# A change to a kernel

A Trainium2 kernel in raw Bass. Each change is traced through the code before it is run; then its result is given, and at the end why.

## The inputs

From the reference program:

~~~python
kernel_name = 'mk_xattn_ffn_d1_seqx_r8_f5f931'
~~~

The reference program's inputs, by name, type and shape:

~~~text
x: float32 [4, 512, 128]
ctx_1024: float32 [4, 77, 128]
L0_xattn_w_q: float32 [128, 128]
L0_xattn_b_q: float32 [128]
L0_xattn_w_kv: float32 [128, 256]
L0_xattn_b_kv: float32 [256]
L0_xattn_w_out: float32 [128, 128]
L0_xattn_b_out: float32 [128]
L0_ffn_gate_w: float32 [8, 128]
L0_ffn_gate_b: float32 [8]
L0_ffn_w1: float32 [8, 128, 176]
L0_ffn_b1: float32 [8, 176]
L0_ffn_w3: float32 [8, 128, 176]
L0_ffn_b3: float32 [8, 176]
L0_ffn_w2: float32 [8, 176, 128]
L0_ffn_b2: float32 [8, 128]
L0_ffn_sw1: float32 [128, 176]
L0_ffn_sb1: float32 [176]
L0_ffn_sw3: float32 [128, 176]
L0_ffn_sb3: float32 [176]
L0_ffn_sw2: float32 [176, 128]
L0_ffn_sb2: float32 [128]
~~~

## The kernel

This version passes the check below. Parts that the changes do not touch are left out, as marked.

~~~python
from contextlib import ExitStack
import concourse.bass as bass
from concourse import mybir
from concourse.alu_op_type import AluOpType as ALU
B, S, D, Z = 4, 512, 128, 77
HEADS, HD = 16, 8
E, HID = 8, 176
P = 128
NT = S // P
HZ = HEADS * Z
NZC = -(-HZ // P)
HZP = NZC * P
HALF = HZ // 2
QUART = HZ // 4
VC = HD + 1
VW_W = HEADS * VC
WIN_HEADS = 11
NFC = -(-(E + 1) * HID // P)
NEC = E * HID // P
FP = NFC * P
BANK = 512
EPS = 1e-5
MASK = 1e12
GW = 96
REP = 3 * Z
CHUNKS = list(range(NEC, NFC)) + list(range(NEC))
assert NEC * P == E * HID
C_ID, C_HM, C_TRI, C_ZM, C_LT = 0, P, P + HEADS, P + HEADS + Z, P + HEADS + Z + NZC * HEADS
C_END = C_LT + E * E
V_BQ, V_BK, V_BV, V_B1, V_B3 = 0, 1, 2, 3, 3 + NFC
V_BO = V_B3 + NFC
V_GB = V_BO + D
V_END = V_GB + E
def build(nc, x, ctx_t, ctx_rep, w_q, w_kv, w_out, gate_wt, w1, w3, w2, b2, vecs, consts, sel_rows, out):
    f32, f32r = mybir.dt.float32, mybir.dt.float32r
    ACT = mybir.ActivationFunctionType
    AX = mybir.AxisListType.X
    st = ExitStack()
    with st:
        def sb(name, cols, dt=f32):
            return st.enter_context(nc.sbuf_tensor(name, [P, cols], dt))
        def bank(name, n=1):
            return st.enter_context(nc.psum_tensor(name, [P, n * BANK], f32))
        def sem(name):
            return st.enter_context(nc.semaphore(name))
        x_all = sb("x_all", B * S)
        xb_all = sb("xb_all", B * S)
        ctx_sb = sb("ctx_sb", B * Z)
        rep_all = sb("rep_all", B * REP)
        rep_cur = sb("rep_cur", REP)
        wq_sb = sb("wq_sb", D)
        wkv_sb = sb("wkv_sb", 2 * D)
# ... lines 53 to 68 left out
        vw = sb("vw", NZC * VW_W)
        stats1, mv1, veps1, rstd1 = sb("stats1", B * NT * 6), sb("mv1", B * NT * 2), sb("veps1", B * NT), sb("rstd1", B * NT)
        stats2, mv2, veps2, rstd2 = sb("stats2", NT * 6), sb("mv2", NT * 2), sb("veps2", NT), sb("rstd2", NT)
        nmr1, nmr2 = sb("nmr1", B * NT), sb("nmr2", NT)
        mhalf = sb("mhalf", B * NT)
        spare = sb("spare", 1)
        xn1, xn2 = sb("xn1", S), sb("xn2", S)
# ... lines 76 to 91 left out
        rwt = sb("rwt", S, f32r)
        u_sb = [sb(f"u_sb{i}", S) for i in range(2)]
        p_sb = [sb(f"p_sb{i}", S) for i in range(2)]
        t_sb = [sb(f"t_sb{i}", S) for i in range(2)]
        pr_sb = [sb(f"pr_sb{i}", S) for i in range(2)]
        h_sb = [sb(f"h_sb{i}", S) for i in range(3)]
        h_hi = [sb(f"h_hi{i}", S, f32r) for i in range(3)]
        h_lo = [sb(f"h_lo{i}", S, f32r) for i in range(3)]
        y_sb = sb("y_sb", S)
# ... lines 101 to 104 left out
        ps_rb = bank("ps_rb")
# ... lines 106 to 110 left out
        rw3 = rw[:, :].rearrange("p (t n) -> p t n", t=NT)
        def tile_of(ap, t):
            return ap[:, t * P:(t + 1) * P]
        def group(g):
            return range(4 * g, min(4 * g + 4, NZC))
        def routed(n):
            return CHUNKS[n] < NEC
        NSH = NFC - NEC
        x0_in, x_in = sem("x0_in"), sem("x_in")
        attn_in, wo_in = sem("attn_in"), sem("wo_in")
        ffn_in = sem("ffn_in")
        out_done = sem("out_done")
        pads = sem("pads")
        wq_split, k_proj, k_bias, k_split = sem("wq_split"), sem("k_proj"), sem("k_bias"), sem("k_split")
        ones_ready, xb_ready = sem("ones_ready"), sem("xb_ready")
        w2_half, w_his, w_split = sem("w2_half"), sem("w_his"), sem("w_split")
        ln1_stats, ln1_mv, ln1_eps, ln1_rstd = (sem(n) for n in ("ln1_stats", "ln1_mv", "ln1_eps", "ln1_rstd"))
        ln2_stats, ln2_mv, ln2_eps, ln2_rstd = (sem(n) for n in ("ln2_stats", "ln2_mv", "ln2_eps", "ln2_rstd"))
        ln1_shift, ln2_shift = sem("ln1_shift"), sem("ln2_shift")
        xn1_ready, xn2_ready = sem("xn1_ready"), sem("xn2_ready")
        kb_ready, rep_ready = sem("kb_ready"), sem("rep_ready")
        vp_ready, vw_ready = sem("vp_ready"), sem("vw_ready")
        xt_ps_ready, xt_hi_ready, xt_lo_ready = sem("xt_ps_ready"), sem("xt_hi_ready"), sem("xt_lo_ready")
        q_ps_ready, q_hi_ready, q_lo_ready = sem("q_ps_ready"), sem("q_hi_ready"), sem("q_lo_ready")
# ... lines 135 to 144 left out
        t_ready, rb_ready, pr_ready, h_ready = sem("t_ready"), sem("rb_ready"), sem("pr_ready"), sem("h_ready")
        h_hi_ready = sem("h_hi_ready")
        h_lo_ready, down_done = sem("h_lo_ready"), sem("down_done")
        y_moved = sem("y_moved")
        N_ATTN_IN, N_FFN_IN, N_PADS = 6, 10, 13
# ... lines 150 to 157 left out
        def _(sp):
            sp.dma_start(x_all[:, 0:S], x[0, :, :]).then_inc(x0_in, 16)
            sp.dma_start(vec[:, :], vecs).then_inc(attn_in, 16)
            sp.dma_start(wkv_sb[:, :], w_kv).then_inc(attn_in, 16)
            sp.dma_start(ctx_sb[:, :], ctx_t).then_inc(attn_in, 16)
            sp.dma_start(cst[:, :], consts).then_inc(attn_in, 16)
            sp.dma_start(wq_sb[:, :], w_q).then_inc(attn_in, 16)
            sp.dma_start(rep_all[:, :], ctx_rep).then_inc(attn_in, 16)
            sp.dma_start(x_all[:, S:B * S].rearrange("p (b n) -> p b n", b=B - 1),
                         x[1:B, :, :].rearrange("b p n -> p b n")).then_inc(x_in, 16)
            sp.dma_start(wo_sb[:, :], w_out).then_inc(wo_in, 16)
            sp.dma_start(w1_sb[:, 0:(E + 1) * HID], w1).then_inc(ffn_in, 16)
            sp.dma_start(w3_sb[:, 0:(E + 1) * HID], w3).then_inc(ffn_in, 16)
            sp.dma_start(w2_sb[:, 0:FP - D], w2[:, 0:FP - D]).then_inc(ffn_in, 16)
            last = (E + 1) * HID - (NFC - 1) * P
            sp.wait_ge(pads, 5)
            sp.dma_start(w2_sb[0:last, FP - D:FP], w2[0:last, FP - D:FP]).then_inc(ffn_in, 16)
            sp.dma_start(gw_sb[:, 0:E], gate_wt).then_inc(ffn_in, 16)
            for q in range(3):
                sp.dma_start(b2_sb[32 * q:32 * q + E + 1, :], b2).then_inc(ffn_in, 16)
            for q in range(2):
                sp.dma_start(sel_sb[32 * q:32 * q + E, :], sel_rows).then_inc(ffn_in, 16)
            with sp.Fori(0, B) as b:
                sp.wait_ge(y_moved, b + 2)
                sp.dma_start(out[b, :, :], y_sb[:, :]).then_inc(out_done, 16)
            sp.wait_ge(out_done, 16 * (B + 1))
        @block.gpsimd
        def _(pool):
            pool.memset(mhalf[:, :], -0.5).then_inc(pads, 1)
            for pad in (w2_sb[:, FP - D:FP], b2_sb[:, :], sel_sb[:, :], gw_sb[:, :], w1_sb[:, (E + 1) * HID:FP],
                        w3_sb[:, (E + 1) * HID:FP], lg[0][:, HZ:HZP], lg[1][:, HZ:HZP], rw[:, :]):
                pool.memset(pad, 0.0).then_inc(pads, 1)
            pool.wait_ge(pads, 10)
            for q in range(3):
                pool.memset(rw3[:, :, 32 * q + E:32 * q + E + 1], 1.0).then_inc(pads, 1)
            def rstd_step(out_, in_):
                return pool.tensor_tensor(out_, in_, mhalf[:, 0:in_.shape[1]], ALU.pow)
            def keys(a):
                pool.wait_ge(mx_ready, 2 * NT * a + 1)
                for kb, k in ((kb_hi, k_hi), (kb_lo, k_lo)):
                    pool.tensor_tensor(kb[:, :].rearrange("p (h z) -> p h z", h=HEADS),
                                       k[:, bass.ds(a * Z, Z)].bitcast(f32).unsqueeze(1).broadcast_to([P, HEADS, Z]),
                                       cst[:, C_HM:C_HM + HEADS].unsqueeze(2).broadcast_to([P, HEADS, Z]),
                                       ALU.mult).then_inc(kb_ready, 1)
                pool.wait_ge(vw_ready, 3 * a + 1)
                pool.tensor_copy(rep_cur[:, :], rep_all[:, bass.ds(a * REP, REP)]).then_inc(rep_ready, 1)
            def weights():
                third = slice(64, 96)
                pool.wait_ge(w_his, 1)
                pool.wait_ge(xb_ready, 1)
                pool.tensor_tensor(b2_st[third, :], b2_sb[third, :], b2_st[third, :].bitcast(f32), ALU.subtract).then_inc(w_split, 1)
                pool.wait_ge(w_split, 1)
                for i, (lo, w, hi) in enumerate(((w1_lo, w1_sb, w1_hi), (w3_lo, w3_sb, w3_hi), (w2_lo, w2_sb, w2_hi))):
                    pool.wait_ge(w_his, 2 + i)
                    pool.tensor_tensor(lo[:, :], w[:, :], hi[:, :].bitcast(f32), ALU.subtract).then_inc(w_split, 1)
            def lower(f, n):
                k = f * NFC + n
                pool.wait_ge(h_hi_ready, k + 1)
                pool.wait_ge(down_done, k + 1)
                pool.tensor_tensor(h_lo[n % 3][:, :], h_sb[n % 3][:, :], h_hi[n % 3][:, :].bitcast(f32),
                                   ALU.subtract).then_inc(h_lo_ready, 1)
            def body(a, f):
                if f is None:
                    pool.wait_ge(ln1_eps, 1)
                    rstd_step(rstd1[:, 0:NT], veps1[:, 0:NT]).then_inc(ln1_rstd, 1)
                    pool.wait_ge(attn_in, 16 * N_ATTN_IN)
                    pool.wait_ge(k_split, 2)
                if a is not None:
                    keys(a)
                if f is None:
                    pool.wait_ge(ln1_eps, 2)
                    rstd_step(rstd1[:, NT:B * NT], veps1[:, NT:B * NT]).then_inc(ln1_rstd, 1)
                    pool.wait_ge(x_in, 16)
                    pool.wait_ge(x0_in, 16)
                    pool.tensor_tensor(xb_all[:, :].rearrange("p (t d) -> p t d", d=D),
                                       x_all[:, :].rearrange("p (t d) -> p t d", d=D),
                                       vec[:, V_BO:V_BO + D].unsqueeze(1).broadcast_to([P, B * NT, D]),
                                       ALU.add).then_inc(xb_ready, 1)
                    weights()
                for n in range(NFC):
                    if f is not None:
                        lower(f, n)
                    if n == 8 and a is not None:
                        pool.wait_ge(ln2_eps, a + 1)
                        rstd_step(rstd2[:, :], veps2[:, :]).then_inc(ln2_rstd, 1)
            pipeline(pool, body)
        @block.scalar
        def _(act):
            for s, credit in ((pt_moved, 1), (u_moved, 1), (y_moved, 1), (out_done, 16)):
                act.sem_inc(s, credit)
            act.wait_ge(k_proj, 1)
            act.activation(k_f[:, :], ps_t[:, 0:B * Z], ACT.Identity, bias=bk).then_inc(k_bias, 1)
            def weights(i):
                if i == 0:
                    act.wait_ge(ffn_in, 16 * N_FFN_IN)
                    act.wait_ge(pads, N_PADS)
                    act.activation(w2_sb[:, NEC * P:FP], w2_sb[:, NEC * P:FP], ACT.Copy, scale=0.5).then_inc(w2_half, 1)
                    act.activation(b2_st[:, :], b2_sb[:, :], ACT.Copy).then_inc(w_his, 1)
                if i == 2:
                    act.wait_ge(w2_half, 1)
                hi, w = ((w1_hi, w1_sb), (w3_hi, w3_sb), (w2_hi, w2_sb), (sel, sel_sb))[i]
                act.activation(hi[:, :], w[:, :], ACT.Copy).then_inc(w_his, 1)
            def normalise_1(a):
                if type(a) is int:
                    act.wait_ge(ln1_shift, 1)
                else:
                    act.wait_ge(ln1_shift, 2)
                    act.wait_ge(xt_ps_ready, a)
                for t in range(NT):
                    act.activation(tile_of(xn1, t), x_all[:, bass.ds(a * S + t * P, P)], ACT.Identity,
                                   bias=nmr1[:, bass.ds(a * NT + t, 1)], scale=rstd1[:, bass.ds(a * NT + t, 1)]).then_inc(xn1_ready, 1)
            def normalise_2(a):
                act.wait_ge(ln2_shift, a + 1)
                for t in range(NT):
                    act.activation(tile_of(xn2, t), tile_of(x1, t), ACT.Identity,
                                   bias=nmr2[:, t:t + 1], scale=rstd2[:, t:t + 1]).then_inc(xn2_ready, 1)
            def xt_upper(a):
                act.wait_ge(xt_ps_ready, a + 1)
                act.activation(xt_hi[:, :], ps_t[:, :], ACT.Copy).then_inc(xt_hi_ready, 1)
            def q_upper(a):
                act.wait_ge(q_ps_ready, a + 1)
                act.activation(q_hi[:, :], ps_m[:, :], ACT.Identity, bias=bq).then_inc(q_hi_ready, 1)
            def exps(a, half):
                t, g = divmod(half, 2)
                part = lg[t % 2][:, g * HALF:(g + 1) * HALF]
                act.wait_ge(lg_sub, a * 2 * NT + half + 2)
                act.activation(part, part, ACT.Exp).then_inc(exp_done, 1)
            def move_pt(a, t, g):
                cols = min(BANK, HZP - g * BANK)
                act.wait_ge(pt_ps_ready, a * 3 * NT + 3 * t + g + 1)
                if t >= 2 and g == 0:
                    act.wait_ge(av_ready, a * NT + t - 1)
                act.activation(pt[t % 2][:, g * BANK:g * BANK + cols], ps_t[:, 0:cols], ACT.Copy).then_inc(pt_moved, 1)
            def move_aot(a):
                act.wait_ge(aot_ps_ready, a + 1)
                act.activation(aot[:, :], ps_t[:, :], ACT.Identity, bias=bv).then_inc(aot_ready, 1)
# ... lines 294 to 303 left out
            def rwt_upper(f):
                act.wait_ge(rwt_ps_ready, f + 1)
                act.activation(rwt[:, :], ps_t[:, :], ACT.Copy).then_inc(rwt_hi_ready, 1)
# ... lines 307 to 312 left out
            def tanh_step(f, n):
                act.wait_ge(p_ready, f * NFC + n + 3)
                act.activation(t_sb[n % 2][:, :], p_sb[n % 2][:, :], ACT.Tanh, scale=0.5).then_inc(t_ready, 1)
            def upper(f, n):
                k = f * NFC + n
                act.wait_ge(h_ready, k + 1)
                act.wait_ge(down_done, k + 1)
                act.activation(h_hi[n % 3][:, :], h_sb[n % 3][:, :], ACT.Copy).then_inc(h_hi_ready, 1)
            def move_y(f):
                act.wait_ge(down_done, f * NFC + NFC + 3)
                act.wait_ge(out_done, 16 * f + 16)
                act.activation(y_sb[:, :], ps_y[:, :], ACT.Copy).then_inc(y_moved, 1)
            def body(a, f):
                at, ff = a is not None, f is not None
                if at:
                    normalise_1(a)
                if ff:
                    tanh_step(f, 0)
                if at:
                    xt_upper(a)
                for n in range(1, NFC):
                    t = n - T0
                    if ff:
                        u_step(f, n)
                    if at and n == 1:
                        q_upper(a)
                    if at and 0 <= t < NT:
                        move_pt(a, t, 0)
                    if ff:
                        upper(f, n - 1)
                    if ff and n == 2:
                        rwt_upper(f)
                    if at and 0 <= t < NT:
                        move_pt(a, t, 1)
                    if at and -1 <= t < NT - 1:
                        exps(a, 2 * t + 2)
                    if at and 0 <= t < NT:
                        move_pt(a, t, 2)
                    if at and t == NT:
                        move_aot(a)
                    if at and t == NT + 2:
                        normalise_2(a)
                    if at and n == NFC - 1:
                        move_x2(a)
                        x2_upper(a)
                    if ff:
                        tanh_step(f, n)
                    if at and -1 <= t < NT - 1:
                        exps(a, 2 * t + 3)
                    if not ff and 0 <= t < 4:
                        weights(t)
                if ff:
                    upper(f, NFC - 1)
                if at:
                    router_exp(a)
                    u_step(a, 0)
                if ff:
                    move_y(f)
            pipeline(act, body)
        @block.vector
        def _(dve):
            for s, credit in ((lg_sub, 1), (mx_ready, 1), (vw_ready, 1), (p_ready, 2), (pr_ready, 1), (down_done, 3), (h_lo_ready, 3)):
                dve.sem_inc(s, credit)
            def ln1(first, tiles):
                for t in tiles:
                    dve.bn_stats(stats1[:, 6 * t:6 * t + 6], tile_of(x_all, t)).then_inc(ln1_stats, 1)
                for t in tiles:
                    dve.wait_ge(ln1_stats, t + 1)
                    dve.bn_aggr(mv1[:, 2 * t:2 * t + 2], stats1[:, 6 * t:6 * t + 6]).then_inc(ln1_mv, 1)
                t0, t1 = tiles[0], tiles[-1] + 1
                dve.wait_ge(ln1_mv, t1)
                dve.tensor_scalar(veps1[:, t0:t1], mv1[:, 2 * t0:2 * t1].rearrange("p (t s) -> p t s", s=2)[:, :, 1], EPS, None,
                                  ALU.add).then_inc(ln1_eps, 1)
            def shift1(part, tiles):
                t0, t1 = tiles[0], tiles[-1] + 1
                dve.wait_ge(ln1_rstd, part + 1)
                dve.scalar_tensor_tensor(nmr1[:, t0:t1], mv1[:, 2 * t0:2 * t1].rearrange("p (t s) -> p t s", s=2)[:, :, 0], -1.0,
                                         rstd1[:, t0:t1], ALU.mult, ALU.mult).then_inc(ln1_shift, 1)
            def xt_lower(a):
                dve.wait_ge(xt_hi_ready, a + 1)
                dve.tensor_tensor(xt_lo[:, :], ps_t[:, :], xt_hi[:, :].bitcast(f32), ALU.subtract).then_inc(xt_lo_ready, 1)
            def q_lower(a):
                dve.wait_ge(q_hi_ready, a + 1)
                dve.scalar_tensor_tensor(q_lo[:, :], ps_m[:, :], bq, q_hi[:, :].bitcast(f32),
                                         ALU.add, ALU.subtract).then_inc(q_lo_ready, 1)
            def values(a, g):
                c0, n = group(g)[0], len(group(g))
                dve.wait_ge(vp_ready, 3 * a + g + 1)
                dve.tensor_tensor(vw4[:, c0:c0 + n, :, 0:HD],
                                  (ps_m if g == 1 else ps_t)[:, 0:n * P].rearrange("p (c h v) -> p c h v", c=n, v=HD),
                                  cst[:, C_ZM + c0 * HEADS:C_ZM + (c0 + n) * HEADS]
                                  .rearrange("p (c h) -> p c h", c=n).unsqueeze(3).broadcast_to([P, n, HEADS, HD]),
                                  ALU.mult).then_inc(vw_ready, 1)
            def logits(a, half):
                t, g = divmod(half, 2)
                k = a * 2 * NT + half
                dst = lg[t % 2][:, g * HALF:(g + 1) * HALF].rearrange("p (a h z) -> p a h z", a=2, z=Z)
                m = mx[:, g * 8:g * 8 + 8].rearrange("p (a h) -> p a h", a=2)
                src = lg_half
                dve.wait_ge(lg_ready, k + 1)
                if half >= 4:
                    dve.wait_ge(pt_ps_ready, a * 3 * NT + 3 * (t - 1))
                if t == 0:
                    for i in range(2):
                        dve.tensor_tensor(dst[:, i], src[:, i],
                                          cst[:, C_TRI:C_TRI + Z].unsqueeze(1).broadcast_to([P, 4, Z]),
                                          ALU.subtract).then_inc(lg_masked, 1)
                    src = dst
                    dve.wait_ge(lg_masked, 4 * a + 2 * g + 2)
                dve.tensor_reduce(m, src, AX, ALU.max).then_inc(mx_ready, 1)
                dve.wait_ge(mx_ready, k + 2)
                dve.tensor_tensor(dst, src, m.unsqueeze(3).broadcast_to([P, 2, 4, Z]), ALU.subtract).then_inc(lg_sub, 1)
            def normalise(a, pr):
                src = ps_m[:, 0:2 * VW_W].rearrange("p (t h v) -> p t h v", t=2, v=VC)
                rd = rden[:, :].rearrange("p (t h) -> p t h", t=2)
                dve.wait_ge(av_ready, a * NT + 2 * pr + 2)
                dve.reciprocal(rd, src[:, :, :, HD]).then_inc(rden_ready, 1)
                dve.wait_ge(rden_ready, 2 * a + pr + 1)
                dve.tensor_tensor(ao[:, 2 * pr * P:2 * (pr + 1) * P].rearrange("p (t h v) -> p t h v", t=2, v=HD),
                                  src[:, :, :, 0:HD], rd.unsqueeze(3).broadcast_to([P, 2, HEADS, HD]),
                                  ALU.mult).then_inc(ao_ready, 1)
            def residual(a):
                dve.wait_ge(proj_ready, a + 1)
                dve.wait_ge(xb_ready, 1)
                dve.tensor_tensor(x1[:, :], ps_m[:, :], xb_all[:, bass.ds(a * S, S)], ALU.add).then_inc(x1_ready, 1)
            def ln2(a):
                dve.wait_ge(x1_ready, a + 1)
                for t in range(NT):
                    dve.bn_stats(stats2[:, 6 * t:6 * t + 6], tile_of(x1, t)).then_inc(ln2_stats, 1)
                dve.wait_ge(ln2_stats, a * NT + NT)
                dve.memset(spare[:, :], 0.0)
                for t in range(NT):
                    dve.bn_aggr(mv2[:, 2 * t:2 * t + 2], stats2[:, 6 * t:6 * t + 6]).then_inc(ln2_mv, 1)
                dve.wait_ge(ln2_mv, a * NT + NT)
                dve.tensor_scalar(veps2[:, :], mv2[:, :].rearrange("p (t s) -> p t s", s=2)[:, :, 1], EPS, None,
                                  ALU.add).then_inc(ln2_eps, 1)
            def shift2(a):
                dve.wait_ge(ln2_rstd, a + 1)
                dve.scalar_tensor_tensor(nmr2[:, :], mv2[:, :].rearrange("p (t s) -> p t s", s=2)[:, :, 0], -1.0,
                                         rstd2[:, :], ALU.mult, ALU.mult).then_inc(ln2_shift, 1)
            def x2_lower(f):
                dve.wait_ge(x2_hi_ready, f + 1)
                dve.tensor_tensor(x2t_lo[:, :], x2t[:, :], x2t_hi[:, :].bitcast(f32), ALU.subtract).then_inc(x2_lo_ready, 1)
            LINKS = 11
            def link(f, i, ins):
# ... lines 458 to 463 left out
            def router_scores(f):
                scores = ps_m[:, 0:NT * GW].rearrange("p (t n) -> p t n", t=NT)[:, :, 0:E]
                dve.wait_ge(gate_ready, f + 1)
                link(f, 1, dve.tensor_reduce(gmax[:, :], scores, AX, ALU.max))
                dve.tensor_tensor(tok(ge), scores, per_token(gmax), ALU.subtract).then_inc(gsub_ready, 1)
# ... lines 469 to 475 left out
            def router_rank(f):
                gt = cgt[:, :].rearrange("p (n f) -> p n f", f=E)
                mine = tok(gbias).unsqueeze(3).broadcast_to([P, NT, E, E])
                others = tok(gbias).unsqueeze(2).broadcast_to([P, NT, E, E])
                dve.tensor_tensor(cgt[:, :].rearrange("p (t e f) -> p t e f", e=E, f=E), others, mine, ALU.is_gt)
                last = dve.tensor_tensor(ceq[:, :].rearrange("p (t e f) -> p t e f", e=E, f=E), others, mine, ALU.is_equal)
                link(f, 6, last)
                eqt = ceq[:, :].rearrange("p (t n) -> p t n", t=NT)
                link(f, 7, dve.tensor_tensor(eqt, eqt, cst[:, C_LT:C_LT + E * E].unsqueeze(1).broadcast_to([P, NT, E * E]), ALU.mult))
                link(f, 8, dve.tensor_tensor(cgt[:, :], cgt[:, :], ceq[:, :], ALU.add))
                link(f, 9, dve.tensor_reduce(rank[:, :], gt, AX, ALU.add))
                link(f, 10, dve.tensor_scalar(chosen[:, :], rank[:, :], 2.0, None, ALU.is_lt))
                link(f, 11, dve.tensor_tensor(tok(gs), tok(gs), tok(chosen), ALU.mult))
                for q in range(3):
                    last = dve.tensor_copy(rw3[:, :, 32 * q:32 * q + E], tok(gs))
                last.then_inc(rw_ready, 1)
            def rwt_lower(f):
                dve.wait_ge(rwt_hi_ready, f + 1)
                dve.tensor_tensor(rwt[32:64, :], ps_t[32:64, :], rwt[32:64, :].bitcast(f32),
                                  ALU.subtract).then_inc(rwt_ready, 1)
            def p_step(f, n):
                k, c = f * NFC + n, CHUNKS[n]
                dve.wait_ge(v_ready, k + 2)
                dve.wait_ge(u_moved, k + 2)
                if n >= 2:
                    dve.wait_ge(t_ready, k - 1)
                    if not routed(n - 2):
                        dve.wait_ge(h_ready, k - 1)
                dve.scalar_tensor_tensor(p_sb[n % 2][:, :], ps_v[:, :], vec[:, V_B3 + c:V_B3 + c + 1],
                                         u_sb[n % 2][:, :], ALU.add, ALU.mult).then_inc(p_ready, 1)
            def h_step(f, n):
                k = f * NFC + n
                gate = p_sb[n % 2]
                if routed(n):
                    e = f * NEC + n - NSH
                    dve.wait_ge(p_ready, k + 3)
                    dve.wait_ge(rb_ready, e + 1)
                    gate = pr_sb[n % 2]
                    dve.wait_ge(h_ready, k - 1)
                    dve.tensor_tensor(gate[:, :], ps_rb[:, :], p_sb[n % 2][:, :], ALU.mult).then_inc(pr_ready, 1)
                    dve.wait_ge(pr_ready, e + 2)
                dve.wait_ge(t_ready, k + 1)
                dve.wait_ge(h_lo_ready, k + 1)
                dve.scalar_tensor_tensor(h_sb[n % 3][:, :], t_sb[n % 2][:, :], 1.0, gate[:, :],
                                         ALU.add, ALU.mult).then_inc(h_ready, 1)
            def body(a, f):
                at, ff = a is not None, f is not None
                if not ff:
                    dve.wait_ge(x0_in, 16)
                    ln1(0, range(0, NT))
                    dve.wait_ge(attn_in, 16 * N_ATTN_IN)
                    dve.tensor_copy(wq_hi[:, :], wq_sb[:, :]).then_inc(wq_split, 1)
                    dve.wait_ge(wq_split, 1)
                    dve.tensor_tensor(wq_lo[:, :], wq_sb[:, :], wq_hi[:, :].bitcast(f32), ALU.subtract).then_inc(wq_split, 1)
                    dve.wait_ge(k_bias, 1)
                    dve.tensor_copy(k_hi[:, :], k_f[:, :]).then_inc(k_split, 1)
                    dve.wait_ge(k_split, 1)
                    dve.tensor_tensor(k_lo[:, :], k_f[:, :], k_hi[:, :].bitcast(f32), ALU.subtract).then_inc(k_split, 1)
                    dve.wait_ge(pads, N_PADS)
                    shift1(0, range(0, NT))
                    dve.tensor_copy(vw4[:, :, :, HD], cst[:, C_ZM:C_ZM + NZC * HEADS].rearrange("p (c h) -> p c h", c=NZC)) \
                        .then_inc(ones_ready, 1)
                if ff:
                    router_softmax(f)
                if at:
                    xt_lower(a)
                if ff:
                    h_step(f, 0)
                for n in range(1, NFC):
                    t = n - T0
                    if at and n == 1:
                        q_lower(a)
                    if ff and n == 3:
                        rwt_lower(f)
                    if ff and n == 2:
                        h_step(f, 1)
                    if at and n == 2:
                        values(a, 0)
                        values(a, 1)
                    if at and t == NT:
                        normalise(a, 1)
                    if ff and n >= 3:
                        h_step(f, n - 1)
                    if at and -1 <= t < NT - 1:
                        logits(a, 2 * t + 2)
                    if ff:
                        p_step(f, n)
                    if ff and n == 1:
                        router_rank(f)
                    if at and n == 3:
                        values(a, 2)
                    if at and -1 <= t < NT - 1:
                        logits(a, 2 * t + 3)
                    if at and t == 2:
                        normalise(a, 0)
                    if at and t == NT + 1:
                        residual(a)
                        ln2(a)
                    if at and t == NT + 2:
                        shift2(a)
                    if not ff and n == 1:
                        dve.wait_ge(x_in, 16)
                        ln1(1, range(NT, B * NT))
                    if not ff and n == 4:
                        shift1(1, range(NT, B * NT))
                if at:
                    x2_lower(a)
                if ff:
                    h_step(f, NFC - 1)
                if at:
                    router_scores(a)
                    p_step(a, 0)
            pipeline(dve, body)
        @block.tensor
        def _(pe):
            pe.sem_inc(v_ready, 1)
            def three(dst, hi, lo, mhi, mlo, start=True, stop=True):
                pe.matmul(dst, hi, mhi, start=start, stop=False)
                pe.matmul(dst, hi, mlo, start=False, stop=False)
                return pe.matmul(dst, lo, mhi, start=False, stop=stop)
            def transposes(src):
                for t in range(NT):
                    last = pe.transpose(tile_of(ps_t, t), tile_of(src, t), ident)
                return last
            pe.wait_ge(attn_in, 16 * N_ATTN_IN)
            pe.matmul(ps_t[:, 0:B * Z], wkv_sb[:, 0:D], ctx_sb[:, :], start=True, stop=True).then_inc(k_proj, 1)
            pe.wait_ge(k_bias, 1)
            def turn_x(a, f):
                pe.wait_ge(xn1_ready, a * NT + NT)
                transposes(xn1).then_inc(xt_ps_ready, 1)
            def queries(a, f):
                pe.wait_ge(xt_hi_ready, a + 1)
                pe.wait_ge(xt_lo_ready, a + 1)
                if f is None:
                    pe.wait_ge(wq_split, 2)
                else:
                    pe.wait_ge(gsub_ready, f + 1)
                three(ps_m[:, :], wq_hi[:, :], wq_lo[:, :], xt_hi[:, :], xt_lo[:, :]).then_inc(q_ps_ready, 1)
            def values(a, g, f):
                if g == 0:
                    pe.wait_ge(rep_ready, a + 1)
                    pe.wait_ge(xt_hi_ready, a + 1)
                    pe.wait_ge(xt_lo_ready, a + 1)
                elif g == 1:
                    pe.wait_ge(q_hi_ready, a + 1)
                    pe.wait_ge(q_lo_ready, a + 1)
                elif f is not None:
                    pe.wait_ge(rwt_ready, f + 1)
                else:
                    pe.wait_ge(vw_ready, 3 * a + 2)
                dst = ps_m if g == 1 else ps_t
                for c in group(g):
                    o = c * P % Z
                    last = pe.matmul(tile_of(dst, c - 4 * g), rep_cur[:, o:o + P], wkv_sb[:, D:2 * D], start=True, stop=True)
                last.then_inc(vp_ready, 1)
            def logits(a, half):
                t, g = divmod(half, 2)
                k = a * 2 * NT + half
                if half == 0:
                    pe.wait_ge(kb_ready, 2 * a + 2)
                    pe.wait_ge(q_hi_ready, a + 1)
                    pe.wait_ge(q_lo_ready, a + 1)
                pe.wait_ge(lg_sub, k + 1)
                for i in range(2):
                    cols = slice(g * HALF + i * QUART, g * HALF + (i + 1) * QUART)
                    last = three(ps_lg[:, i * BANK:i * BANK + QUART], tile_of(q_hi, t), tile_of(q_lo, t), kb_hi[:, cols], kb_lo[:, cols])
                last.then_inc(lg_ready, 1)
            def turn_probs(a, t, g):
                k = a * 3 * NT + 3 * t + g
                if g == 0:
                    pe.wait_ge(exp_done, a * 2 * NT + 2 * t + 2)
                    if t == 0:
                        pe.wait_ge(vw_ready, 3 * a + 4)
                pe.wait_ge(pt_moved, k + 1)
                for c in group(g):
                    last = pe.transpose(tile_of(ps_t, c - 4 * g), tile_of(lg[t % 2], c), ident)
                last.then_inc(pt_ps_ready, 1)
# ... lines 653 to 675 left out
            def turn_x2(a):
                pe.wait_ge(xn2_ready, a * NT + NT)
                transposes(xn2).then_inc(x2_ps_ready, 1)
# ... lines 679 to 684 left out
            def up_u(f, n):
                k, c = f * NFC + n, CHUNKS[n]
                pe.wait_ge(u_moved, k + 1)
                three(ps_u[:, :], tile_of(w1_hi, c), tile_of(w1_lo, c), x2t_hi[:, :], x2t_lo[:, :]).then_inc(u_ready, 1)
            def up_v(f, n):
                k, c = f * NFC + n, CHUNKS[n]
                pe.wait_ge(p_ready, k + 2)
                three(ps_v[:, :], tile_of(w3_hi, c), tile_of(w3_lo, c), x2t_hi[:, :], x2t_lo[:, :]).then_inc(v_ready, 1)
            def spread(f, n):
                pe.wait_ge(pr_ready, f * NEC + n - NSH + 1)
                pe.matmul(ps_rb[:, :], tile_of(sel, CHUNKS[n]), rwt[:, :], start=True, stop=True).then_inc(rb_ready, 1)
            def down(f, n, stop=False):
                c = CHUNKS[n]
                pe.wait_ge(h_lo_ready, f * NFC + n + 4)
                return three(ps_y[:, :], tile_of(w2_hi, c), tile_of(w2_lo, c), h_hi[n % 3][:, :], h_lo[n % 3][:, :],
                             start=False, stop=stop).then_inc(down_done, 1)
            def start_y(f):
                pe.wait_ge(rwt_ready, f + 1)
                pe.wait_ge(y_moved, f + 1)
                pe.matmul(ps_y[:, :], b2_st[:, :], rwt[:, :], start=True, stop=False)
                for t in range(NT):
                    pe.matmul(tile_of(ps_y, t), tile_of(x1, t), ident, start=False, stop=False)
            def turn_rw(a, f):
                pe.wait_ge(rw_ready, f + 1)
                if a is not None:
                    pe.wait_ge(vw_ready, 3 * a + 2)
                transposes(rw).then_inc(rwt_ps_ready, 1)
            def body(a, f):
                at, ff = a is not None, f is not None
                if at:
                    turn_x(a, f)
                for n in range(1, NFC):
                    t = n - T0
                    if ff:
                        up_u(f, n)
                    if ff and n == 3:
                        start_y(f)
                    if ff and routed(n - 1):
                        spread(f, n - 1)
                    if at and n == 1:
                        queries(a, f)
                    if at and n == 2:
                        values(a, 1, f)
                    if at and 0 <= t < NT:
                        turn_probs(a, t, 0)
                    if at and -1 <= t < NT - 1:
                        logits(a, 2 * t + 2)
                    if at and 0 <= t < NT:
                        turn_probs(a, t, 1)
                    if at and t == NT + 1:
                        project(a)
                    if ff and n >= 3:
                        down(f, n - 3)
                    if at and 0 <= t < NT:
                        turn_probs(a, t, 2)
                    if at and n == NFC - 1:
                        turn_x2(a)
                    if ff:
                        up_v(f, n)
                    if at and n == 1:
                        values(a, 0, f)
                    if ff and n == 2:
                        turn_rw(a, f)
                    if at and n == 3:
                        values(a, 2, f)
                    if at and -1 <= t < NT - 1:
                        logits(a, 2 * t + 3)
                    if at and 0 <= t < NT:
                        weigh(a, t)
                    if at and t == NT:
                        turn_ao(a)
                if ff:
                    spread(f, NFC - 1)
                    down(f, NFC - 3)
                if at:
                    router(a)
                    pe.wait_ge(w_split, 4)
                    pe.wait_ge(x2_hi_ready, a + 1)
                    pe.wait_ge(x2_lo_ready, a + 1)
                    up_u(a, 0)
                    up_v(a, 0)
                if ff:
                    down(f, NFC - 2)
                    down(f, NFC - 1, stop=True)
            pipeline(pe, body)
def kernel(**inputs):
# ... lines 771 to 781 left out
    ctx_rep = np.concatenate([ctx, ctx, ctx], axis=2).reshape(D, B * REP)
# ... lines 783 to 794 left out
        np.eye(P, dtype=f),
# ... lines 796 to 809 left out
    args = [nc.dram_tensor(k, v.shape, mybir.dt.from_np(v.dtype), kind="ExternalInput").ap() for k, v in arrays.items()]
    out = nc.dram_tensor("out", (B, D, S), mybir.dt.float32, kind="ExternalOutput").ap()
# ... lines 812 to 815 left out
~~~

## The check

Each version is built for the chip and then run in the instruction-level simulator with its race detector on. The run must end, and the outputs must be finite and agree with the reference within bounds. A version can fail by a data race, a semaphore race, a deadlock, NaN or inf, wrong values, a read of memory that it has not written, or a refusal by the build. The simulator fills memory that was never written with NaN and refuses most reads of bytes that still belong to an earlier tile. The race detector takes semaphore waits and drains, with what follows from them, as order. Queue order serves between TensorE's matmuls and transposes, except in the row-tile case below; on another engine it does not order a compute instruction's write after an earlier compute instruction's read, whatever the distance. It also counts as data races, when nothing orders them, two engines on one PSUM bank and 32-partition quadrant, reads included; two matmuls from different row tiles of one tiling mode into one bank and quadrant; and two Pool instructions in which different Q7 cores both read or both write the same 16 partitions, the cores being counted from each operand's start partition. A wait on an engine's compute instruction covers its earlier compute instructions. Most reads of SBUF or PSUM bytes last written under another tensor's name are refused, padding included.

## Change 1, to the kernel above

~~~diff
--- before.py
+++ after.py
@@ -46,7 +46,6 @@
         x_all = sb("x_all", B * S)
         xb_all = sb("xb_all", B * S)
         ctx_sb = sb("ctx_sb", B * Z)
-        rep_all = sb("rep_all", B * REP)
         rep_cur = sb("rep_cur", REP)
         wq_sb = sb("wq_sb", D)
         wkv_sb = sb("wkv_sb", 2 * D)
@@ -69,7 +68,7 @@
         vw = sb("vw", NZC * VW_W)
         stats1, mv1, veps1, rstd1 = sb("stats1", B * NT * 6), sb("mv1", B * NT * 2), sb("veps1", B * NT), sb("rstd1", B * NT)
         stats2, mv2, veps2, rstd2 = sb("stats2", NT * 6), sb("mv2", NT * 2), sb("veps2", NT), sb("rstd2", NT)
-        nmr1, nmr2 = sb("nmr1", B * NT), sb("nmr2", NT)
+        nmr2 = sb("nmr2", NT)
         mhalf = sb("mhalf", B * NT)
         spare = sb("spare", 1)
         xn1, xn2 = sb("xn1", S), sb("xn2", S)
@@ -126,9 +125,9 @@
         w2_half, w_his, w_split = sem("w2_half"), sem("w_his"), sem("w_split")
         ln1_stats, ln1_mv, ln1_eps, ln1_rstd = (sem(n) for n in ("ln1_stats", "ln1_mv", "ln1_eps", "ln1_rstd"))
         ln2_stats, ln2_mv, ln2_eps, ln2_rstd = (sem(n) for n in ("ln2_stats", "ln2_mv", "ln2_eps", "ln2_rstd"))
-        ln1_shift, ln2_shift = sem("ln1_shift"), sem("ln2_shift")
-        xn1_ready, xn2_ready = sem("xn1_ready"), sem("xn2_ready")
-        kb_ready, rep_ready = sem("kb_ready"), sem("rep_ready")
+        ln1_done, ln2_shift = sem("ln1_done"), sem("ln2_shift")
+        xn2_ready = sem("xn2_ready")
+        kb_ready, rep_in, xn1_in = sem("kb_ready"), sem("rep_in"), sem("xn1_in")
         vp_ready, vw_ready = sem("vp_ready"), sem("vw_ready")
         xt_ps_ready, xt_hi_ready, xt_lo_ready = sem("xt_ps_ready"), sem("xt_hi_ready"), sem("xt_lo_ready")
         q_ps_ready, q_hi_ready, q_lo_ready = sem("q_ps_ready"), sem("q_hi_ready"), sem("q_lo_ready")
@@ -162,7 +161,7 @@
             sp.dma_start(ctx_sb[:, :], ctx_t).then_inc(attn_in, 16)
             sp.dma_start(cst[:, :], consts).then_inc(attn_in, 16)
             sp.dma_start(wq_sb[:, :], w_q).then_inc(attn_in, 16)
-            sp.dma_start(rep_all[:, :], ctx_rep).then_inc(attn_in, 16)
+            sp.dma_start(rep_cur[:, :], ctx_rep[:, 0:REP]).then_inc(attn_in, 16)
             sp.dma_start(x_all[:, S:B * S].rearrange("p (b n) -> p b n", b=B - 1),
                          x[1:B, :, :].rearrange("b p n -> p b n")).then_inc(x_in, 16)
             sp.dma_start(wo_sb[:, :], w_out).then_inc(wo_in, 16)
@@ -177,9 +176,16 @@
                 sp.dma_start(b2_sb[32 * q:32 * q + E + 1, :], b2).then_inc(ffn_in, 16)
             for q in range(2):
                 sp.dma_start(sel_sb[32 * q:32 * q + E, :], sel_rows).then_inc(ffn_in, 16)
-            with sp.Fori(0, B) as b:
-                sp.wait_ge(y_moved, b + 2)
-                sp.dma_start(out[b, :, :], y_sb[:, :]).then_inc(out_done, 16)
+            with sp.Fori(1, B) as b:
+                sp.wait_ge(vp_ready, 3 * b)
+                sp.dma_start(rep_cur[:, :], ctx_rep[:, bass.ds(b * REP, REP)]).then_inc(rep_in, 16)
+                sp.wait_ge(ln1_done, B * NT)
+                sp.wait_ge(xt_ps_ready, b)
+                sp.dma_start(xn1[:, :], x_all[:, bass.ds(b * S, S)]).then_inc(xn1_in, 16)
+                sp.wait_ge(y_moved, b + 1)
+                sp.dma_start(out[b - 1, :, :], y_sb[:, :]).then_inc(out_done, 16)
+            sp.wait_ge(y_moved, B + 1)
+            sp.dma_start(out[B - 1, :, :], y_sb[:, :]).then_inc(out_done, 16)
             sp.wait_ge(out_done, 16 * (B + 1))
         @block.gpsimd
         def _(pool):
@@ -199,8 +205,6 @@
                                        k[:, bass.ds(a * Z, Z)].bitcast(f32).unsqueeze(1).broadcast_to([P, HEADS, Z]),
                                        cst[:, C_HM:C_HM + HEADS].unsqueeze(2).broadcast_to([P, HEADS, Z]),
                                        ALU.mult).then_inc(kb_ready, 1)
-                pool.wait_ge(vw_ready, 3 * a + 1)
-                pool.tensor_copy(rep_cur[:, :], rep_all[:, bass.ds(a * REP, REP)]).then_inc(rep_ready, 1)
             def weights():
                 third = slice(64, 96)
                 pool.wait_ge(w_his, 1)
@@ -257,15 +261,6 @@
                     act.wait_ge(w2_half, 1)
                 hi, w = ((w1_hi, w1_sb), (w3_hi, w3_sb), (w2_hi, w2_sb), (sel, sel_sb))[i]
                 act.activation(hi[:, :], w[:, :], ACT.Copy).then_inc(w_his, 1)
-            def normalise_1(a):
-                if type(a) is int:
-                    act.wait_ge(ln1_shift, 1)
-                else:
-                    act.wait_ge(ln1_shift, 2)
-                    act.wait_ge(xt_ps_ready, a)
-                for t in range(NT):
-                    act.activation(tile_of(xn1, t), x_all[:, bass.ds(a * S + t * P, P)], ACT.Identity,
-                                   bias=nmr1[:, bass.ds(a * NT + t, 1)], scale=rstd1[:, bass.ds(a * NT + t, 1)]).then_inc(xn1_ready, 1)
             def normalise_2(a):
                 act.wait_ge(ln2_shift, a + 1)
                 for t in range(NT):
@@ -324,8 +319,6 @@
                 act.activation(y_sb[:, :], ps_y[:, :], ACT.Copy).then_inc(y_moved, 1)
             def body(a, f):
                 at, ff = a is not None, f is not None
-                if at:
-                    normalise_1(a)
                 if ff:
                     tanh_step(f, 0)
                 if at:
@@ -338,18 +331,18 @@
                         q_upper(a)
                     if at and 0 <= t < NT:
                         move_pt(a, t, 0)
+                    if at and 0 <= t < NT:
+                        move_pt(a, t, 1)
+                    if at and t == NT + 1:
+                        move_aot(a)
+                    if ff and n == 3:
+                        rwt_upper(f)
                     if ff:
                         upper(f, n - 1)
-                    if ff and n == 2:
-                        rwt_upper(f)
-                    if at and 0 <= t < NT:
-                        move_pt(a, t, 1)
                     if at and -1 <= t < NT - 1:
                         exps(a, 2 * t + 2)
                     if at and 0 <= t < NT:
                         move_pt(a, t, 2)
-                    if at and t == NT:
-                        move_aot(a)
                     if at and t == NT + 2:
                         normalise_2(a)
                     if at and n == NFC - 1:
@@ -383,11 +376,13 @@
                 dve.wait_ge(ln1_mv, t1)
                 dve.tensor_scalar(veps1[:, t0:t1], mv1[:, 2 * t0:2 * t1].rearrange("p (t s) -> p t s", s=2)[:, :, 1], EPS, None,
                                   ALU.add).then_inc(ln1_eps, 1)
-            def shift1(part, tiles):
-                t0, t1 = tiles[0], tiles[-1] + 1
+            def normalise1(part, tiles):
                 dve.wait_ge(ln1_rstd, part + 1)
-                dve.scalar_tensor_tensor(nmr1[:, t0:t1], mv1[:, 2 * t0:2 * t1].rearrange("p (t s) -> p t s", s=2)[:, :, 0], -1.0,
-                                         rstd1[:, t0:t1], ALU.mult, ALU.mult).then_inc(ln1_shift, 1)
+                if part == 1:
+                    dve.wait_ge(xb_ready, 1)
+                for t in tiles:
+                    dve.tensor_scalar(tile_of(xn1 if part == 0 else x_all, t), tile_of(x_all, t), mv1[:, 2 * t:2 * t + 1],
+                                      rstd1[:, t:t + 1], ALU.subtract, ALU.mult).then_inc(ln1_done, 1)
             def xt_lower(a):
                 dve.wait_ge(xt_hi_ready, a + 1)
                 dve.tensor_tensor(xt_lo[:, :], ps_t[:, :], xt_hi[:, :].bitcast(f32), ALU.subtract).then_inc(xt_lo_ready, 1)
@@ -435,10 +430,11 @@
                 dve.wait_ge(proj_ready, a + 1)
                 dve.wait_ge(xb_ready, 1)
                 dve.tensor_tensor(x1[:, :], ps_m[:, :], xb_all[:, bass.ds(a * S, S)], ALU.add).then_inc(x1_ready, 1)
-            def ln2(a):
+            def stats2_step(a):
                 dve.wait_ge(x1_ready, a + 1)
                 for t in range(NT):
                     dve.bn_stats(stats2[:, 6 * t:6 * t + 6], tile_of(x1, t)).then_inc(ln2_stats, 1)
+            def ln2(a):
                 dve.wait_ge(ln2_stats, a * NT + NT)
                 dve.memset(spare[:, :], 0.0)
                 for t in range(NT):
@@ -503,21 +499,25 @@
                         dve.wait_ge(h_ready, k - 1)
                 dve.scalar_tensor_tensor(p_sb[n % 2][:, :], ps_v[:, :], vec[:, V_B3 + c:V_B3 + c + 1],
                                          u_sb[n % 2][:, :], ALU.add, ALU.mult).then_inc(p_ready, 1)
-            def h_step(f, n):
-                k = f * NFC + n
-                gate = p_sb[n % 2]
+            def multiply(f, n):
                 if routed(n):
-                    e = f * NEC + n - NSH
+                    k, e = f * NFC + n, f * NEC + n - NSH
+                    dve.wait_ge(h_ready, k - 1)
                     dve.wait_ge(p_ready, k + 3)
                     dve.wait_ge(rb_ready, e + 1)
-                    gate = pr_sb[n % 2]
-                    dve.wait_ge(h_ready, k - 1)
-                    dve.tensor_tensor(gate[:, :], ps_rb[:, :], p_sb[n % 2][:, :], ALU.mult).then_inc(pr_ready, 1)
-                    dve.wait_ge(pr_ready, e + 2)
+                    dve.tensor_tensor(pr_sb[n % 2][:, :], ps_rb[:, :], p_sb[n % 2][:, :], ALU.mult).then_inc(pr_ready, 1)
+            def gate(f, n):
+                k, src = f * NFC + n, p_sb[n % 2]
+                if routed(n):
+                    dve.wait_ge(pr_ready, f * NEC + n - NSH + 2)
+                    src = pr_sb[n % 2]
                 dve.wait_ge(t_ready, k + 1)
                 dve.wait_ge(h_lo_ready, k + 1)
-                dve.scalar_tensor_tensor(h_sb[n % 3][:, :], t_sb[n % 2][:, :], 1.0, gate[:, :],
+                dve.scalar_tensor_tensor(h_sb[n % 3][:, :], t_sb[n % 2][:, :], 1.0, src[:, :],
                                          ALU.add, ALU.mult).then_inc(h_ready, 1)
+            def h_step(f, n):
+                multiply(f, n)
+                gate(f, n)
             def body(a, f):
                 at, ff = a is not None, f is not None
                 if not ff:
@@ -532,56 +532,62 @@
                     dve.wait_ge(k_split, 1)
                     dve.tensor_tensor(k_lo[:, :], k_f[:, :], k_hi[:, :].bitcast(f32), ALU.subtract).then_inc(k_split, 1)
                     dve.wait_ge(pads, N_PADS)
-                    shift1(0, range(0, NT))
+                    normalise1(0, range(0, NT))
                     dve.tensor_copy(vw4[:, :, :, HD], cst[:, C_ZM:C_ZM + NZC * HEADS].rearrange("p (c h) -> p c h", c=NZC)) \
                         .then_inc(ones_ready, 1)
                 if ff:
                     router_softmax(f)
+                    h_step(f, 0)
                 if at:
                     xt_lower(a)
-                if ff:
-                    h_step(f, 0)
                 for n in range(1, NFC):
                     t = n - T0
+                    if at and t == 2:
+                        normalise(a, 0)
+                    if at and t == NT:
+                        normalise(a, 1)
                     if at and n == 1:
                         q_lower(a)
-                    if ff and n == 3:
-                        rwt_lower(f)
-                    if ff and n == 2:
-                        h_step(f, 1)
+                    if ff and n == 1:
+                        p_step(f, n)
+                        router_rank(f)
                     if at and n == 2:
                         values(a, 0)
                         values(a, 1)
-                    if at and t == NT:
-                        normalise(a, 1)
+                    if ff and n == 2:
+                        p_step(f, n)
+                        h_step(f, n - 1)
+                    if ff and n == 3:
+                        rwt_lower(f)
                     if ff and n >= 3:
                         h_step(f, n - 1)
                     if at and -1 <= t < NT - 1:
                         logits(a, 2 * t + 2)
-                    if ff:
+                    if at and t == NT + 1:
+                        residual(a)
+                    if at and t == NT + 2:
+                        ln2(a)
+                    if ff and n >= 3:
                         p_step(f, n)
-                    if ff and n == 1:
-                        router_rank(f)
                     if at and n == 3:
                         values(a, 2)
                     if at and -1 <= t < NT - 1:
                         logits(a, 2 * t + 3)
-                    if at and t == 2:
-                        normalise(a, 0)
                     if at and t == NT + 1:
-                        residual(a)
-                        ln2(a)
+                        stats2_step(a)
                     if at and t == NT + 2:
                         shift2(a)
                     if not ff and n == 1:
                         dve.wait_ge(x_in, 16)
                         ln1(1, range(NT, B * NT))
                     if not ff and n == 4:
-                        shift1(1, range(NT, B * NT))
+                        normalise1(1, range(NT, B * NT))
+                if ff:
+                    multiply(f, NFC - 1)
                 if at:
                     x2_lower(a)
                 if ff:
-                    h_step(f, NFC - 1)
+                    gate(f, NFC - 1)
                 if at:
                     router_scores(a)
                     p_step(a, 0)
@@ -600,8 +606,11 @@
             pe.wait_ge(attn_in, 16 * N_ATTN_IN)
             pe.matmul(ps_t[:, 0:B * Z], wkv_sb[:, 0:D], ctx_sb[:, :], start=True, stop=True).then_inc(k_proj, 1)
             pe.wait_ge(k_bias, 1)
-            def turn_x(a, f):
-                pe.wait_ge(xn1_ready, a * NT + NT)
+            def turn_x(a):
+                if type(a) is int:
+                    pe.wait_ge(ln1_done, NT)
+                else:
+                    pe.wait_ge(xn1_in, 16 * a)
                 transposes(xn1).then_inc(xt_ps_ready, 1)
             def queries(a, f):
                 pe.wait_ge(xt_hi_ready, a + 1)
@@ -613,7 +622,8 @@
                 three(ps_m[:, :], wq_hi[:, :], wq_lo[:, :], xt_hi[:, :], xt_lo[:, :]).then_inc(q_ps_ready, 1)
             def values(a, g, f):
                 if g == 0:
-                    pe.wait_ge(rep_ready, a + 1)
+                    if type(a) is not int:
+                        pe.wait_ge(rep_in, 16 * a)
                     pe.wait_ge(xt_hi_ready, a + 1)
                     pe.wait_ge(xt_lo_ready, a + 1)
                 elif g == 1:
@@ -712,42 +722,51 @@
             def body(a, f):
                 at, ff = a is not None, f is not None
                 if at:
-                    turn_x(a, f)
+                    turn_x(a)
                 for n in range(1, NFC):
                     t = n - T0
                     if ff:
                         up_u(f, n)
-                    if ff and n == 3:
-                        start_y(f)
-                    if ff and routed(n - 1):
-                        spread(f, n - 1)
+                    if ff and n == 1:
+                        up_v(f, n)
                     if at and n == 1:
                         queries(a, f)
+                        values(a, 0, f)
                     if at and n == 2:
                         values(a, 1, f)
+                    if ff and n == 2:
+                        up_v(f, n)
+                    if ff and n == 3:
+                        turn_rw(a, f)
+                    if at and n == 3:
+                        logits(a, 0)
+                    if ff and n == 3:
+                        up_v(f, n)
+                        start_y(f)
+                        spread(f, n - 1)
+                        down(f, n - 3)
+                    if at and n == 3:
+                        values(a, 2, f)
+                        logits(a, 1)
+                    if ff and n >= 4:
+                        spread(f, n - 1)
                     if at and 0 <= t < NT:
                         turn_probs(a, t, 0)
-                    if at and -1 <= t < NT - 1:
+                    if at and 0 <= t < NT - 1:
                         logits(a, 2 * t + 2)
                     if at and 0 <= t < NT:
                         turn_probs(a, t, 1)
                     if at and t == NT + 1:
                         project(a)
-                    if ff and n >= 3:
+                    if ff and n >= 4:
                         down(f, n - 3)
                     if at and 0 <= t < NT:
                         turn_probs(a, t, 2)
                     if at and n == NFC - 1:
                         turn_x2(a)
-                    if ff:
+                    if ff and n >= 4:
                         up_v(f, n)
-                    if at and n == 1:
-                        values(a, 0, f)
-                    if ff and n == 2:
-                        turn_rw(a, f)
-                    if at and n == 3:
-                        values(a, 2, f)
-                    if at and -1 <= t < NT - 1:
+                    if at and 0 <= t < NT - 1:
                         logits(a, 2 * t + 3)
                     if at and 0 <= t < NT:
                         weigh(a, t)
~~~

### Trace

1. Hunks in order.
- Allocation: `rep_all` and `nmr1` go; `rep_cur`, `xn1` stay.
- Semaphores: `ln1_shift`, `xn1_ready`, `rep_ready` go; `ln1_done`, `rep_in`, `xn1_in` come.
- Sync queue: `rep_cur` is loaded directly; a loop over 1..3 reloads `rep_cur`, copies a batch of `x_all` into `xn1`, and stores `out[b - 1]`; the last store follows the loop.
- Pool: the copy into `rep_cur` and its `vw_ready` wait go.
- ScalarE: `normalise_1` goes; `move_pt(a, t, 1)`, `rwt_upper`, `move_aot` move.
- VectorE: `normalise1` writes `xn1` or `x_all`; `ln2` and `h_step` are split; `p_step`, `residual`, `normalise` move.
- TensorE: new waits in `turn_x` and `values`; `turn_rw`, `up_v`, `logits`, `values` move.

2. Constants. 9*176 = 1584 gives NFC = 13, NEC = 11, NSH = 2, NZC = 10. `CHUNKS` is 11, 12, 0..10, so n = 0 and 1 are not routed. `T0` is in a left-out line; `logits(a, 0)` at n == 3 matches VectorE's t = -1 if `T0` is 4. `pipeline` is left out; the int test and `f is None` fit body(0, None), body(a, a-1), body(None, 3).

3. `rep_cur`. Does a reload overwrite live data? Batch 0 comes under `attn_in`, still six DMAs, and TensorE waits for all 96 at its start. At b = 1 Sync waits `vp_ready` 3; each batch adds exactly three and there is no credit, so all batch 0 reads are over. b = 3 waits 9. TensorE waits `rep_in` 16*a, reached by exactly a reloads. The next reload follows `vp_ready`, whose matmuls followed that wait, so increments of two reloads cannot mix. The largest column is 76 + 128 = 204, within 231.

4. `xn1`. For batch 0 VectorE writes four tiles, and `pe.wait_ge(ln1_done, NT)` needs 4, met by part 0 alone. For b = 1 Sync waits `ln1_done` 16 (4 + 12) and `xt_ps_ready` 1, which orders both the VectorE write and TensorE's read before the copy. TensorE then waits `xn1_in` 16. At b = 3 the values are 16, 3 and 48. The Trainium skill says that a DMA's data has landed only at the full 16; these waits are for full multiples, with one copy in flight.

5. In-place normalisation of tiles 4..15. Who else uses `x_all`? Pool's `xb_all` add, closed by `dve.wait_ge(xb_ready, 1)`; `bn_stats`, closed by the waits on `ln1_stats` inside `ln1`. The loads are covered by `x_in`. `mv1` is ordered by `ln1_mv`, `rstd1` by `ln1_rstd` 2. Both scalars are fp32 [P, 1] columns, and output and input are the same bytes. Could Pool be waiting on VectorE here? Before `xb_ready` Pool needs `mx_ready` 1 (the credit), `ln1_eps` 2 (n == 1), and `x_in`; VectorE blocks only at n == 4. The arithmetic is (x - mean) * rstd, as before.

6. The lost `xn1_ready` wait also put ScalarE's earlier reads of `ps_t` before `turn_x`. What does so now? At the end of the previous body TensorE has `pe.wait_ge(x2_hi_ready, a + 1)`, and `x2_upper` follows `move_x2` on ScalarE. A wait on a compute instruction covers that engine's earlier compute instructions. For batch 0, `k_bias` serves.

7. `ps_t` through n = 1..3: `turn_x`; `values(a, 0)` after `xt_hi_ready` and `xt_lo_ready`; `turn_rw` after `vw_ready` 3a + 2 (credit 1 plus group 0); `values(a, 2)` after `rwt_ready`, which VectorE raises after ScalarE's `rwt_hi_ready`. `turn_probs` t = 0 waits 3a + 4. No two engines meet there unordered. `ps_m`: queries follow `gsub_ready`, group 1 follows `q_hi_ready` and `q_lo_ready`.

8. Cycle at n = 3? TensorE: up_u 3, `turn_rw`, logits 0, up_v 3, `start_y`, spread 2, down 0, values 2, logits 1. `start_y` needs `rwt_lower`; VectorE issues that before `h_step(f, 2)`, which needs spread 2. ScalarE does `rwt_upper` before `upper(f, 2)`. up_v 3 needs `p_ready` for p_step 2, issued at n = 2. Logits 1 needs the subtraction of half 0, issued before p_step 3. This drains.

9. n = 1 and 2. up_v 1 needs p_step 0, from the previous body. `h_step(f, 0)` before `xt_lower` needs tanh 0, which heads ScalarE's body. p_step 2 before `h_step(f, 1)` overwrites `p_sb[0]`; it waits `h_ready` and `t_ready` for chunk 0. `tanh_step(f, 2)` overwrites `t_sb[0]` with only a `p_ready` wait: is gate 0 over? It precedes p_step 2 on VectorE, so the wait covers it. For n = 3 gate 1 precedes p_step 3.

10. `multiply`/`gate`. `pr_sb[n % 2]` is rewritten after `h_ready` k - 1, meaning gate n - 2 is done. At the end, multiply 12, `x2_lower`, gate 12: gate waits `pr_ready`, then `p_step(a, 0)` may overwrite `p_sb[0]`. Multiply 12 needs spread 12, which TensorE issues without needing `x2_lower`.

11. n = 4 to 7. ScalarE's second `move_pt` now precedes `upper`. At n = 5 it needs `turn_probs(a, 1, 1)`, behind logits 4, which needs half 3 subtracted at VectorE n = 4. No need for upper 4. `normalise(a, 0)` opens n = 6 and needs weigh 1, the tail of TensorE n = 5; that needs the third `move_pt` at n = 5, after exps 4 and upper 4, both fed by VectorE n = 5. `weigh` is left out, its position unchanged.

12. n = 8 to 10. `normalise(a, 1)` follows weigh 3 (n = 7); `turn_ao` ends n = 8; `move_aot` at n = 9 precedes upper 8; `project` feeds `residual` before p_step 9. The next `ps_t` write is `turn_x2`, behind `xn2_ready` after `move_aot`. Pool stops after lower 8 until `ln2_eps`, now raised at VectorE n = 10. Before that, h_step 9 needs `h_lo_ready` 10 = 3 + 7 lowers, while nine exist. Down 7 needs eight. `shift2` follows p_step 10, whose up_v 10 does not need lower 9. No loop forms.

13. `stats2_step` waits `x1_ready`; `ln2` waits `ln2_stats`. `start_y` reads the old `x1` at n = 3, and `residual` follows `proj_ready`, later on TensorE.

14. Output. b = 1 waits `y_moved` 2 (credit 1 plus batch 0) after both feeds for batch 1 were issued. The last waits 5. Stores: four, so `out_done` = 16 + 64 = 80, the final wait. `move_y` waits 16f + 16, unchanged. Indices are 0..3.

15. Weighing. No fault was found. The riskiest access is the Sync copy into `xn1` with the lost ScalarE ordering; `sp.wait_ge(xt_ps_ready, b)` and the end-of-body `x2_hi_ready` wait close it. What remains open is in left-out helpers whose neighbours moved. The forecast is a pass.

Verdict before the run: it passes the check (chance of passing: 83 in 100).

### Result

The version passed the check.

## Why change 1 passed

A near version read memory that it had not written, or went out of bounds:

~~~text
RuntimeError: Attempt to read data for sbuf tensor rwt (id: 77) accessed memory that's uninitialized
~~~

From that version to this one:

~~~diff
--- before.py
+++ after.py
@@ -743,6 +743,6 @@
                     if ff and n == 3:
                         up_v(f, n)
+                        start_y(f)
                         spread(f, n - 1)
-                        start_y(f)
                         down(f, n - 3)
                     if at and n == 3:
~~~

The easy place to break is TensorE at n == 3, where `turn_rw` now sits in the same trip as `start_y` and `spread(f, n - 1)`. `spread` multiplies `tile_of(sel, CHUNKS[n])` by `rwt[:, :]`, yet its own wait is on `pr_ready` only: `f * NEC + n - NSH + 1`. At f = 0, n = 2 that is 1, met by VectorE's opening credit.

So the order must come from `pe.wait_ge(rwt_ready, f + 1)` in `start_y`. `rwt_lower` raises `rwt_ready` after waiting for `rwt_hi_ready`, so that wait covers ScalarE's write of all of `rwt` and VectorE's write of partitions 32 to 63. TensorE passes it before issuing the next matmul.

The near version issues `spread(f, n - 1)` before `start_y(f)`. `up_v` ahead of it waits for `p_step(f, 2)` only, which VectorE issues before `rwt_lower`; `logits(a, 0)` does not wait for `rwt` either. The message names `rwt` as uninitialized; the read is likely that first spread. The message does not name the instruction.

The rule that a read must follow the write comes from the check; the missing wait comes from the code. At later f the early spread would have nothing ordering it after the new `rwt`; not run.

On a chip. No chip run of this version is shown, and a pass in the simulator leaves that open.

The trace in hindsight. The forecast was right, but the trace never tested the access that the near version breaks. Step 8 lists "start_y, spread 2" in the right order and uses it only to rule out a cycle; that `spread` reads `rwt` under `start_y`'s wait is not said, and step 15 names the copy into `xn1` as riskiest instead.

False: step 5, "VectorE blocks only at n == 4". VectorE also waits on Pool before the loop, at `dve.wait_ge(pads, N_PADS)` and for `ln1_rstd` 1; Pool can meet both, so the conclusion stands. The other recounted numbers hold.

Steps 2, 6, 11, 12 and 13 lean partly on left-out lines (`T0`, `x2_upper`, `move_x2`, `weigh`, `turn_ao`, `project`). The pass settles those doubts for the simulator only.

To carry over. When matmuls are reordered on one queue, list for each the operands its own wait does not cover and find the earlier wait on that queue that does. Count opening credits: here `pr_ready` 1 was met before `rwt` was written.
